# A change to a kernel

A Trainium2 kernel in Tile for eight cores. Each change is traced through the code before it is run; then its result is given, and at the end why.

## The inputs

From the reference program:

~~~python
kernel_name = 'mk_seq_preln_d1_jaxref_r4_b820ba'
~~~

The reference program's inputs, by name, type and shape, before any split over the cores:

~~~text
L0_attn_x: bfloat16 [4, 1024, 256]
L0_attn_wq: bfloat16 [256, 256]
L0_attn_bq: bfloat16 [256]
L0_attn_wk: bfloat16 [256, 256]
L0_attn_bk: bfloat16 [256]
L0_attn_wv: bfloat16 [256, 256]
L0_attn_bv: bfloat16 [256]
L0_attn_wo: bfloat16 [256, 256]
L0_attn_bo: bfloat16 [256]
L0_ffn_wqkv: bfloat16 [2, 256, 1536]
L0_ffn_q_scale: bfloat16 [2, 64]
L0_ffn_k_scale: bfloat16 [2, 64]
L0_ffn_wo: bfloat16 [2, 512, 256]
L0_ffn_ln_g: bfloat16 [2, 256]
L0_ffn_ln_b: bfloat16 [2, 256]
L0_ffn_w1: bfloat16 [2, 256, 1364]
L0_ffn_b1: bfloat16 [2, 1364]
L0_ffn_w2: bfloat16 [2, 682, 256]
L0_ffn_b2: bfloat16 [2, 256]
~~~

## The kernel

This version passes the check below. Lines that stand in the diff are not repeated here, as marked.

~~~python
import numpy as np
import ml_dtypes
import concourse.bass as bass
import concourse.tile as tile
from concourse import mybir
from concourse.libnrt import (
    PhysicalAddress,
    get_dma_mask_from_physical,
    logical_to_physical_core_id,
)
F32 = mybir.dt.float32
BF = mybir.dt.bfloat16
AF = mybir.ActivationFunctionType
OP = mybir.AluOpType
# ... lines 15 to 21 stand in the diff
    return {
        "L0_attn_x": (("core_a", "core_b"), None, None),
        "L0_attn_wq": (None, hb),
        "L0_attn_wk": (None, hb),
        "L0_attn_wv": (None, hb),
        "L0_attn_bq": (hb,),
        "L0_attn_bk": (hb,),
        "L0_attn_bv": (hb,),
    }
def _bf(a):
    return np.ascontiguousarray(a.astype(np.float32)).astype(ml_dtypes.bfloat16)
def _consts():
    p = np.arange(128)
    ident = np.eye(128)
    ones = np.full((128, 128), 1.0 / 256.0)
    blk = (p[:, None] // 32 == np.arange(4)[None, :]).astype(np.float64)
    one_col = np.ones((128, 128))
    key, qry = p[:, None], p[None, :]
    mask = np.concatenate([np.where(key >= qry, 0.0, -1e9), np.where(key <= qry, 0.0, -1e9)], axis=1)
    fixed = np.concatenate([ident, ones, blk, one_col, mask], axis=1)
    half = np.arange(0, 64, 2, dtype=np.float64)
    inv_freq = 1.0 / 10000.0 ** (half / 64.0)
    t = np.arange(-128, 512, dtype=np.float64)
    ang = inv_freq[:, None] * t[None, :]
    base = (half + 0.4 * 64) / (1.4 * 64)
    sc = base[:, None] ** ((t[None, :] - 192.0) / 64.0)
    tab = np.stack(
# ... lines 49 to 56 stand in the diff
def _peer(arm, rank):
    base = arm.logical - arm.logical % 8
    phys = logical_to_physical_core_id(base + rank, arm.node_id_4, trn_type="TRN2")
    pa = PhysicalAddress.from_phys(phys)
    return pa, get_dma_mask_from_physical(arm.pa.phys, phys)
def kernel(tc, ins, outs):
    nc = tc.nc
    V, A, P, T, S = nc.vector, nc.scalar, nc.gpsimd, nc.tensor, nc.sync
    x, out = ins["L0_attn_x"], outs[0]
    c_fix, c_tab, c_hsel, c_hm = _consts()
    d_fix = nc.inline_tensor(c_fix, "c_fix")
    d_tab = nc.inline_tensor(c_tab, "c_tab")
    d_hsel = nc.inline_tensor(c_hsel, "c_hsel")
    d_hm = nc.inline_tensor(c_hm, "c_hm")
    pid = S.partition_id()
    par = S.snap(pid % 2)
    from contextlib import ExitStack
# ... lines 74 to 84 stand in the diff
        return ps1.tile(shape or [128, 512], dt, name="pm", tag="m")
# ... lines 86 to 100 stand in the diff
    for n in ("attn_bq", "attn_bk", "attn_bo", "ffn_q_scale", "ffn_k_scale", "ffn_ln_g", "ffn_ln_b", "ffn_b2", "ffn_b1"):
        ap = ins["L0_" + n]
        size = int(np.prod(ap.shape))
        src = ap[:] if len(ap.shape) == 1 else ap[:, :].flatten()
        (P if n in ("attn_bq", "attn_bk") else S).dma_start(out=vrow[0:1, cur : cur + size], in_=src.unsqueeze(0))
        voff[n] = cur
# ... lines 107 to 113 stand in the diff
    xo = cp.tile([128, 5, 256], BF, name="xo")
    S.dma_start(out=xo[:, 0, :], in_=x[0, bass.ds(par * 384, 128), :])
    S.dma_start(
        out=xo[:, 1:5, :], in_=x[0, bass.ds(par * 512, 512), :].rearrange("(w p) d -> p w d", p=128)
    )
    xrow = cp.tile([1, 256], BF, name="xrow")
    S.dma_start(out=xrow[:], in_=x[0, bass.ds(par * 383, 1), :])
    woa = cp.tile([128, 2, 256], BF, name="woa")
    S.dma_start(out=woa[:], in_=ins["L0_attn_wo"][:, :].rearrange("(c p) d -> p c d", p=128))
    wqkv = cp.tile([128, 2, 2, 1536], BF, name="wqkv")
    wo = cp.tile([128, 2, 4, 256], BF, name="wo")
    w1 = cp.tile([128, 2, 2, 1364], BF, name="w1")
    w2 = cp.tile([128, 2, 6, 256], BF, name="w2")
    tab = cp.tile([128, 4, 640], BF, name="tab")
    S.dma_start(out=tab[:], in_=d_tab[:, :, :])
    for l in range(2):
        S.dma_start(out=wqkv[:, l], in_=ins["L0_ffn_wqkv"][l].rearrange("(c p) d -> p c d", p=128))
        S.dma_start(out=w1[:, l], in_=ins["L0_ffn_w1"][l].rearrange("(c p) d -> p c d", p=128))
        S.dma_start(out=wo[:, l], in_=ins["L0_ffn_wo"][l].rearrange("(c p) d -> p c d", p=128))
        S.dma_start(
            out=w2[:, l, 0:5], in_=ins["L0_ffn_w2"][l, 0:640, :].rearrange("(c p) d -> p c d", p=128)
        )
        S.dma_start(out=w2[0:42, l, 5], in_=ins["L0_ffn_w2"][l, 640:682, :])
    def col(dst, off, width=128, start=True, stop=True):
        T.matmul(dst, lhsT=vrow[0:1, off : off + width], rhs=onec[0:1, 0:1], start=start, stop=stop)
    ca = cp.tile([128, 4], F32, name="ca")
    pc = pm([128, 4])
    col(pc[:, 0:1], voff["attn_bq"])
    col(pc[:, 1:2], voff["attn_bk"])
    col(pc[:, 2:3], voff["attn_bo"])
    col(pc[:, 3:4], voff["attn_bo"] + 128)
    V.tensor_copy(out=ca[:], in_=pc[:])
    eps = cp.tile([128, 1], F32, name="eps")
# ... lines 147 to 177 stand in the diff
            T.matmul(pk[:], lhsT=wa[:, 1, c, :], rhs=zt[:, c, sl], start=c == 0, stop=c == 1)
        A.activation(out=kT[:, sl], in_=pk[:], func=AF.Identity, bias=ca[:, 1:2])
        pqq = pq()
        for c in range(2):
# ... lines 182 to 188 stand in the diff
            w = b * 4 + i
            for c in range(2):
                T.matmul(
                    pv[:, i, :], lhsT=zt[:, c, w * 128 : w * 128 + 128], rhs=wa[:, 2, c, :], start=c == 0, stop=c == 1
                )
        V.tensor_tensor(
            out=va[:, b * 4 : b * 4 + 4, :, 0:16],
            in0=pv[:].rearrange("p w (h d) -> p w h d", d=16),
            in1=bvb[:].rearrange("p (h d) -> p h d", d=16).unsqueeze(1).to_broadcast([128, 4, 8, 16]),
# ... lines 198 to 217 stand in the diff
                    channel_multiplier=-1,
                )
            for h in range(8):
                T.matmul(
                    po[:, h, :], lhsT=pe[:, h, :], rhs=va[:, kb, h, :], start=zero, stop=kb == kbs[-1],
                    skip_group_check=True,
                )
                zero = False
        rc = wk2.tile([128, 8], F32, name="rc")
        V.reciprocal(out=rc[:], in_=po[:, :, 16])
        on = wk2.tile([128, 8, 16], BF, name="on")
        V.tensor_tensor(
            out=on[:], in0=po[:, :, 0:16], in1=rc[:].unsqueeze(2).to_broadcast([128, 8, 16]), op=OP.mult
        )
        op_ = pm([128, 128], BF)
# ... lines 233 to 271 stand in the diff
                T.matmul(
                    pc[:, 2 * i + ab : 2 * i + ab + 1],
                    lhsT=qsx[0:1, i, l, ab].rearrange("p h d -> p (h d)"),
                    rhs=onec[0:1, 0:1], start=True, stop=True,
                )
        for i, n in enumerate(("ffn_ln_g", "ffn_ln_b", "ffn_b2")):
            for c in range(2):
                col(pc[:, 4 + 2 * i + c : 5 + 2 * i + c], voff[n] + l * 256 + c * 128)
        cl = cp.tile([128, 10], F32, name=f"cl{l}")
        V.tensor_copy(out=cl[:], in_=pc[:])
        lb = cp.tile([128, 2], BF, name=f"lb{l}")
        V.tensor_copy(out=lb[:], in_=cl[:, 6:8])
        pb = pm([128, 12])
        for i in range(12):
            o = (i // 6) * HID + (i % 6) * 128
            w = 128 if i % 6 < 5 else 42
            col(pb[0:w, i : i + 1], voff["ffn_b1"] + l * 1364 + o, w, True, False)
            for c in range(2):
                T.matmul(
                    pb[0:w, i : i + 1], lhsT=w1[:, l, c, o : o + w], rhs=lb[:, c : c + 1], start=False, stop=c == 1
                )
        b1 = cp.tile([128, 12], F32, name=f"b1{l}")
        for g in range(2):
            V.tensor_copy(out=b1[:, 6 * g : 6 * g + 5], in_=pb[:, 6 * g : 6 * g + 5])
            V.tensor_copy(out=b1[0:42, 6 * g + 5 : 6 * g + 6], in_=pb[0:42, 6 * g + 5 : 6 * g + 6])
        for c in range(2):
            V.tensor_scalar(out=w1[:, l, c, :], in0=w1[:, l, c, :], scalar1=cl[:, 4 + c : 5 + c], scalar2=None, op0=OP.mult)
        tcs = cp.tile([128, 2, 2, 640], BF, name=f"tc{l}")
        tss = cp.tile([128, 2, 2, 640], BF, name=f"ts{l}")
        for k in range(2):
            for ab in range(2):
                P.tensor_scalar(
                    out=tcs[:, ab, k, :], in0=tab[:, 2 * k, :], scalar1=cl[:, 2 * k + ab : 2 * k + ab + 1], scalar2=1.0,
                    op0=OP.mult, op1=OP.mult,
                )
                P.tensor_scalar(
                    out=tss[:, ab, k, :], in0=tab[:, 2 * k + 1, :], scalar1=cl[:, 2 * k + 1 - ab : 2 * k + 2 - ab],
                    scalar2=-1.0 if ab == 0 else 1.0, op0=OP.mult, op1=OP.mult,
                )
# ... lines 311 to 318 stand in the diff
        xc = wk2.tile([128, 2, n], BF, name="xc", tag=f"xc{n}")
        for c in range(2):
            V.tensor_tensor(out=xc[:, c, :], in0=src[c], in1=pmn[:], op=OP.subtract)
        sq = wk2.tile([128, 2, n], BF, name="lsq", tag=f"lsq{n}")
        V.tensor_tensor(out=sq[:], in0=xc[:], in1=xc[:], op=OP.mult)
        pvr = pm([128, n])
        for c in range(2):
            T.matmul(pvr[:], lhsT=ones, rhs=sq[:, c, :], start=c == 0, stop=c == 1)
        lr = wk2.tile([128, n], F32, name="lr", tag=f"lr{n}")
# ... lines 328 to 337 stand in the diff
                T.matmul(
# ... lines 339 to 364 stand in the diff
                pa, mask = _peer(arm, r ^ 1)
                n = 0
                for d, s_ in pairs:
# ... lines 368 to 558 stand in the diff
    ps = logical_to_physical_core_id(base + src, arm.node_id_4, trn_type="TRN2")
    pd = logical_to_physical_core_id(base + dst, arm.node_id_4, trn_type="TRN2")
    return bin(get_dma_mask_from_physical(ps, pd)).count("1")
~~~

## The check

Each version is built for the chip and then run in the instruction-level simulator with its race detector on. The run must end, and the outputs must be finite and agree with the reference within bounds. A version can fail by a data race, a semaphore race, a deadlock, NaN or inf, wrong values, a read of memory that it has not written, or a refusal by the build. The simulator fills memory that was never written with NaN and refuses most reads of bytes that still belong to an earlier tile. Tile gives a tile its slot at its first write; tiles of one tag take their slots in the order in which the code first writes them, while other ready work may be reordered; a deadlock over slots is found when the kernel is built. The race detector takes semaphore waits and drains, with what follows from them, as order. Queue order serves between TensorE's matmuls and transposes, except in the row-tile case below; on another engine it does not order a compute instruction's write after an earlier compute instruction's read, whatever the distance. It also counts as data races, when nothing orders them, two engines on one PSUM bank and 32-partition quadrant, reads included; two matmuls from different row tiles of one tiling mode into one bank and quadrant; and two Pool instructions in which different Q7 cores both read or both write the same 16 partitions, the cores being counted from each operand's start partition. A wait on an engine's compute instruction covers its earlier compute instructions. Most reads of SBUF or PSUM bytes last written under another tensor's name are refused, padding included.

## Change 1, to the kernel above

~~~diff
--- before.py
+++ after.py
@@ -15,7 +15,8 @@
 POOL = mybir.EngineType.Pool
 GROUPS = [list(range(8))]
 HID = 682
-NT = 641
+C0 = 32
+NT = C0 + 640
 LN2 = float(np.log(2.0))
 def input_shard_spec():
     hb = "hbm"
@@ -49,8 +50,7 @@
         [np.cos(ang) * sc * 8.0, np.sin(ang) * sc * 8.0, np.cos(ang) / sc, np.sin(ang) / sc], axis=1
     )
     tab = np.tile(tab, (4, 1, 1))
-    hsel = np.zeros((128, 8))
-    hsel[p, p // 16] = 1.0
+    hsel = np.stack([p % 32 < 16, p % 32 >= 16], axis=1)
     hm = np.zeros((8, 128, 1))
     hm[1::2] = 1.0
     return _bf(fixed), _bf(tab), hsel.astype(np.float32), hm.astype(np.float32)
@@ -74,11 +74,14 @@
     es = ExitStack()
     cp = es.enter_context(tc.sbuf_pool(name="const", bufs=1))
     wk2 = es.enter_context(tc.sbuf_pool(name="work", bufs=2))
-    wk3 = es.enter_context(tc.sbuf_pool(name="work3", bufs=3))
-    ps2 = es.enter_context(tc.psum_pool(name="ps2", bufs=2))
+    wk4 = es.enter_context(tc.sbuf_pool(name="work4", bufs=4))
+    psS = es.enter_context(tc.psum_pool(name="psS", bufs=1))
     ps1 = es.enter_context(tc.psum_pool(name="ps1", bufs=2))
-    def pS():
-        return ps2.tile([128, 2, 512], F32, name="pS", tag="S")
+    sp = psS.tile([128, 4, 2, 256], F32, name="sp")
+    turn = [0]
+    def half():
+        turn[0] ^= 1
+        return sp[:, :, turn[0], :]
     def pq(shape=None, dt=F32):
         return ps1.tile(shape or [128, 512], dt, name="pq", tag="q")
     def pm(shape=None, dt=F32):
@@ -86,15 +89,15 @@
     A.preload_act_table_set("natural_log_exp_and_others")
     xt = cp.tile([128, 8, 256], BF, name="xt")
     xv = x[0].rearrange("(w p) d -> p w d", p=128)
-    for j in range(4):
-        S.dma_start(out=xt[:, 2 * j : 2 * j + 2, :], in_=xv[:, 2 * j : 2 * j + 2, :])
     fix = cp.tile([128, 644], BF, name="fix")
-    S.dma_start(out=fix[:], in_=d_fix[:, :])
     ident, ones, blk, onec = fix[:, 0:128], fix[:, 128:256], fix[:, 256:260], fix[:, 260:388]
     maskt = fix[:, 388:644]
     wa = cp.tile([128, 3, 2, 128], BF, name="wa")
+    for j in range(4):
+        S.dma_start(out=xt[:, 2 * j : 2 * j + 2, :], in_=xv[:, 2 * j : 2 * j + 2, :])
+    A.dma_start(out=fix[:], in_=d_fix[:, :])
     for i, n in enumerate(("wq", "wk", "wv")):
-        P.dma_start(out=wa[:, i], in_=ins["L0_attn_" + n][:, :].rearrange("(c p) d -> p c d", p=128))
+        A.dma_start(out=wa[:, i], in_=ins["L0_attn_" + n][:, :].rearrange("(c p) d -> p c d", p=128))
     vrow = cp.tile([1, 5120], BF, name="vrow", tag="vg")
     voff = {}
     cur = 0
@@ -107,7 +110,7 @@
         cur += size
     bvb = cp.tile([128, 128], BF, name="bvb")
     P.dma_start(out=bvb[:], in_=ins["L0_attn_bv"][:].unsqueeze(0).to_broadcast([128, 128]))
-    hsel = cp.tile([128, 8], F32, name="hsel")
+    hsel = cp.tile([128, 2], F32, name="hsel")
     P.dma_start(out=hsel[:], in_=d_hsel[:, :])
     hm = cp.tile([128, 1], F32, name="hm")
     S.dma_start(out=hm[:], in_=d_hm[bass.ds(pid, 1), :, :].rearrange("o p f -> (o p) f"))
@@ -147,31 +150,33 @@
     V.memset(eps[:], 1e-5)
     rb = cp.tile([128, 1], F32, name="rb")
     V.memset(rb[:], 8.0 * LN2)
-    zt = cp.tile([128, 2, 1024], BF, name="zt")
-    for j in range(4):
-        mv = wk2.tile([128, 2, 2], F32, name="mv")
-        for i in range(2):
-            st = wk2.tile([128, 6], F32, name="st")
-            V.bn_stats(out=st[:], in_=xt[:, 2 * j + i, :])
-            V.bn_aggr(out=mv[:, i, :], in_=st[:])
-        rs = wk2.tile([128, 2], F32, name="rs")
-        A.activation(out=rs[:], in_=mv[:, :, 1], func=AF.Ln, bias=eps[:])
-        A.activation(out=rs[:], in_=rs[:], func=AF.Exp, scale=-0.5)
-        zp = pm([128, 2, 256], BF)
-        for i in range(2):
-            z = wk2.tile([128, 256], BF, name="z")
-            V.tensor_scalar(
-                out=z[:], in0=xt[:, 2 * j + i, :], scalar1=mv[:, i, 0:1], scalar2=rs[:, i : i + 1],
-                op0=OP.subtract, op1=OP.mult,
-            )
-            for c in range(2):
-                T.transpose(out=zp[:, c, i * 128 : i * 128 + 128], in_=z[:, c * 128 : c * 128 + 128], identity=ident)
-        V.tensor_copy(out=zt[:, :, j * 256 : j * 256 + 256], in_=zp[:])
-    kT = cp.tile([128, 1024], BF, name="kT", tag="kTs")
-    qv = cp.tile([128, 8, 1024], BF, name="qv", tag="big")
     va = cp.tile([128, 8, 8, 17], BF, name="va")
     P.memset(va[:], 1.0)
-    for b in range(2):
+    zt = cp.tile([128, 2, 1024], BF, name="zt")
+    kT = cp.tile([128, 1024], BF, name="kT")
+    qv = cp.tile([128, 2, 1024], BF, name="qv")
+    def prologue(b):
+        for j in (2 * b, 2 * b + 1):
+            mv = wk2.tile([128, 2, 2], F32, name="mv")
+            for i in range(2):
+                st = wk2.tile([128, 6], F32, name="st")
+                V.bn_stats(out=st[:], in_=xt[:, 2 * j + i, :])
+                V.bn_aggr(out=mv[:, i, :], in_=st[:])
+            rs = wk2.tile([128, 2], F32, name="rs")
+            A.activation(out=rs[:], in_=mv[:, :, 1], func=AF.Ln, bias=eps[:])
+            A.activation(out=rs[:], in_=rs[:], func=AF.Exp, scale=-0.5)
+            zp = pm([128, 2, 256], BF)
+            for i in range(2):
+                z = wk2.tile([128, 256], BF, name="z")
+                V.tensor_scalar(
+                    out=z[:], in0=xt[:, 2 * j + i, :], scalar1=mv[:, i, 0:1], scalar2=rs[:, i : i + 1],
+                    op0=OP.subtract, op1=OP.mult,
+                )
+                for c in range(2):
+                    T.transpose(
+                        out=zp[:, c, i * 128 : i * 128 + 128], in_=z[:, c * 128 : c * 128 + 128], identity=ident
+                    )
+            V.tensor_copy(out=zt[:, :, j * 256 : j * 256 + 256], in_=zp[:])
         sl = slice(b * 512, b * 512 + 512)
         pk = pq()
         for c in range(2):
@@ -182,7 +187,7 @@
             T.matmul(pqq[:], lhsT=wa[:, 0, c, :], rhs=zt[:, c, sl], start=c == 0, stop=c == 1)
         qt = wk2.tile([128, 512], BF, name="qt")
         V.tensor_scalar(out=qt[:], in0=pqq[:], scalar1=ca[:, 0:1], scalar2=0.25, op0=OP.add, op1=OP.mult)
-        for v in range(8):
+        for v in range(2):
             V.tensor_scalar(out=qv[:, v, sl], in0=qt[:], scalar1=hsel[:, v : v + 1], scalar2=None, op0=OP.mult)
         pv = pm([128, 4, 128])
         for i in range(4):
@@ -198,20 +203,21 @@
             op=OP.add,
         )
     ot_own = cp.tile([128, 1024], BF, name="ot_own")
-    for qi in range(8):
+    def attend_a(qi):
         po = pq([128, 8, 17])
         qs_ = slice(qi * 128, qi * 128 + 128)
         kbs = [qi] + list(range(qi))
         zero = True
         for kb in kbs:
-            s = pS()
-            for j in range(2):
-                T.matmul(
-                    s[:, j, :].rearrange("p (v q) -> p v q", v=4),
-                    lhsT=kT[:, kb * 128 : kb * 128 + 128], rhs=qv[:, 4 * j : 4 * j + 4, qs_], start=True, stop=True,
-                )
-            pe = wk3.tile([128, 8, 128], BF, name="pe")
-            A.activation(out=pe[:], in_=s[:].rearrange("p j (v q) -> p (j v) q", v=4), func=AF.Exp)
+            s = half()
+            for t in range(4):
+                rows = slice(32 * t, 32 * t + 32)
+                T.matmul(
+                    s[:, t, :].rearrange("p (e q) -> p e q", e=2), lhsT=kT[rows, kb * 128 : kb * 128 + 128],
+                    rhs=qv[rows, :, qs_], start=True, stop=True, tile_position=(32 * t, 0), skip_group_check=True,
+                )
+            pe = wk4.tile([128, 8, 128], BF, name="pe", tag="pex")
+            A.activation(out=pe[:].rearrange("p (t e) q -> p t (e q)", t=4), in_=s, func=AF.Exp)
             if kb == qi:
                 P.affine_select(
                     out=pe[:], in_=pe[:], pattern=[[0, 8], [1, 128]], compare_op=OP.is_ge, fill=0.0, base=0,
@@ -233,39 +239,55 @@
         T.transpose(out=op_[:], in_=on[:].rearrange("p h d -> p (h d)"), identity=ident)
         V.tensor_copy(out=ot_own[:, qs_], in_=op_[:])
     ot = cp.tile([128, 2, NT], BF, name="ot")
-    P.memset(ot[:], 0.0)
-    with tc.collective(replica_groups=GROUPS, shared_outs=[ot[:]], sems=1, alternate_barrier_sems=True) as cc:
-        (sem,) = cc.sems
-        for arm in tc.SwitchCoreId([POOL]):
-            r = arm.logical % 8
-            h = r % 2
-            own = {0: (slice(129, 641), slice(0, 512)), 1: (slice(0, 641), slice(383, 1024))}
-            n = 0
-            for dst in (r, r ^ 1):
-                pa, mask = _peer(arm, dst)
-                d, s_ = own[dst % 2]
-                cc.remote_dma(
-                    ot[:, h, d], ot_own[:, s_], remote_sem=sem, pid=pa.pnc, routing_id=pa.rid, dma_engine_mask=mask
-                )
-                back = _peer_mask(arm, dst, r)
-                n += back
-            cc.wait_inc(sem, n, acquire=[ot[:]])
+    P.memset(ot[:, :, 0 : C0 + 128], 0.0)
+    def exchange_a(piece):
+        w = 4 - piece
+        here = slice(C0 + 128 * w, C0 + 128 * w + 128)
+        shared = [ot[:, :, here]]
+        if piece == 0:
+            shared.append(ot[:, :, C0 : C0 + 128])
+        if piece == 1:
+            shared.append(ot[:, :, 0:C0])
+        with tc.collective(replica_groups=GROUPS, shared_outs=shared, sems=1, alternate_barrier_sems=True) as cc:
+            (sem,) = cc.sems
+            for arm in tc.SwitchCoreId([POOL]):
+                r = arm.logical % 8
+                h = r % 2
+                def parts(dst):
+                    g = w - 1 + 4 * (dst % 2)
+                    out_ = [(here, slice(128 * g, 128 * g + 128))]
+                    if piece == 0 and dst % 2:
+                        out_.append((slice(C0, C0 + 128), slice(384, 512)))
+                    if piece == 1 and dst % 2:
+                        out_.append((slice(0, C0), slice(384 - C0, 384)))
+                    return out_
+                n = 0
+                for dst in (r ^ 1, r):
+                    pa, mask = _peer(arm, dst)
+                    for d, s_ in parts(dst):
+                        cc.remote_dma(
+                            ot[:, h, d], ot_own[:, s_], remote_sem=sem, pid=pa.pnc, routing_id=pa.rid,
+                            dma_engine_mask=mask,
+                        )
+                    n += _peer_mask(arm, dst, r) * len(parts(r))
+                cc.wait_inc(sem, n, acquire=shared)
     lc = []
     qsx = cp.tile([1, 2, 2, 2, 4, 32], BF, name="qsx")
-    for i, n in enumerate(("ffn_q_scale", "ffn_k_scale")):
-        P.tensor_copy(
-            out=qsx[:, i].rearrange("p l a h d -> p (l a) h d"),
-            in_=vrow[0:1, voff[n] : voff[n] + 128].rearrange("p (g d) -> p g d", d=32).unsqueeze(2).to_broadcast([1, 4, 4, 32]),
-        )
     wp = cp.tile([128, 2, 2, 4, 2, 4, 32], BF, name="wp")
-    for l in range(2):
+    def layer_constants(l):
+        if l == 0:
+            for i, n in enumerate(("ffn_q_scale", "ffn_k_scale")):
+                P.tensor_copy(
+                    out=qsx[:, i].rearrange("p l a h d -> p (l a) h d"),
+                    in_=vrow[0:1, voff[n] : voff[n] + 128].rearrange("p (g d) -> p g d", d=32)
+                    .unsqueeze(2).to_broadcast([1, 4, 4, 32]),
+                )
         for c in range(2):
             for ab in range(2):
                 V.tensor_copy(
                     out=wp[:, l, c, :, ab],
                     in_=wqkv[:, l, c, 0:1024].rearrange("p (g h a d) -> p g h a d", g=4, h=4, a=2)[:, :, :, ab, :],
                 )
-    for l in range(2):
         pc = pm([128, 10])
         for i, n in enumerate(("ffn_q_scale", "ffn_k_scale")):
             for ab in range(2):
@@ -311,8 +333,7 @@
         lc.append((cl, b1, tcs, tss))
     x1 = cp.tile([128, 2, NT], BF, name="x1")
     u0 = cp.tile([128, 2, NT], BF, name="u0")
-    spans = [(0, 129)] + [(129 + 128 * i, 128) for i in range(4)]
-    def lnorm(src, dst, t0, n, tag):
+    def lnorm(src, dst, n):
         pmn = pm([128, n])
         for c in range(2):
             T.matmul(pmn[:], lhsT=ones, rhs=src[c], start=c == 0, stop=c == 1)
@@ -328,10 +349,9 @@
         A.activation(out=lr[:], in_=pvr[:], func=AF.Ln, bias=eps[:])
         lr2 = wk2.tile([128, n], BF, name="lr2", tag=f"lr2{n}")
         A.activation(out=lr2[:], in_=lr[:], func=AF.Exp, scale=-0.5)
-        V.tensor_tensor(
-            out=dst[:, :, t0 : t0 + n], in0=xc[:], in1=lr2[:].unsqueeze(1).to_broadcast([128, 2, n]), op=OP.mult
-        )
-    for wi, (t0, n) in enumerate(spans):
+        V.tensor_tensor(out=dst, in0=xc[:], in1=lr2[:].unsqueeze(1).to_broadcast([128, 2, n]), op=OP.mult)
+    def join_a(w):
+        t0, n = (C0 - 1, 129) if w == 0 else (C0 + 128 * w, 128)
         py = pq([128, 2, n])
         for c in range(2):
             for k in range(2):
@@ -339,26 +359,34 @@
                     py[:, c, :], lhsT=woa[:, k, c * 128 : c * 128 + 128], rhs=ot[:, k, t0 : t0 + n],
                     start=k == 0, stop=False,
                 )
-            if wi == 0:
+            if w == 0:
                 T.matmul(py[:, c, 0:1], lhsT=xrow[0:1, c * 128 : c * 128 + 128], rhs=onec[0:1, 0:1], start=False, stop=False)
                 T.matmul(py[:, c, 1:129], lhsT=xo[:, 0, c * 128 : c * 128 + 128], rhs=ident, start=False, stop=True)
             else:
-                T.matmul(py[:, c, :], lhsT=xo[:, wi, c * 128 : c * 128 + 128], rhs=ident, start=False, stop=True)
-            A.activation(out=x1[:, c, t0 : t0 + n], in_=py[:, c, :], func=AF.Identity, bias=ca[:, 2 + c : 3 + c])
-        lnorm([x1[:, c, t0 : t0 + n] for c in range(2)], u0, t0, n, "a")
-    V.tensor_scalar(out=u0[:, :, 0:129], in0=u0[:, :, 0:129], scalar1=hm[:], scalar2=None, op0=OP.mult)
+                T.matmul(py[:, c, :], lhsT=xo[:, w, c * 128 : c * 128 + 128], rhs=ident, start=False, stop=True)
+            V.tensor_scalar(
+                out=x1[:, c, t0 : t0 + n], in0=py[:, c, :], scalar1=ca[:, 2 + c : 3 + c], scalar2=None, op0=OP.add
+            )
+        lnorm([x1[:, c, t0 : t0 + n] for c in range(2)], u0[:, :, t0 : t0 + n], n)
+        if w == 0:
+            V.tensor_scalar(
+                out=u0[:, :, t0 : t0 + n], in0=u0[:, :, t0 : t0 + n], scalar1=hm[:], scalar2=None, op0=OP.mult
+            )
     vb = []
     for i in range(5):
         t = cp.tile([128, 8, 65], BF, name=f"vb{i}")
-        P.memset(t[:], 1.0)
+        P.memset(t[:, :, 64:65], 1.0)
         if i == 0:
             P.tensor_scalar(out=t[:, :, 64], in0=t[:, :, 64], scalar1=hm[:], scalar2=1.0, op0=OP.mult, op1=OP.mult)
         vb.append(t)
     xout = cp.tile([128, 4, 256], BF, name="xout")
+    gath = cp.tile([128, 8, 4, 256], BF, name="gath")
     def sh(u, t0, n):
         return [u[:, 0, t0 : t0 + n], u[:, 1, t0 - 1 : t0 - 1 + n]]
     def pair_send(pairs):
-        with tc.collective(replica_groups=GROUPS, shared_outs=[d for d, _ in pairs], sems=1, alternate_barrier_sems=True) as cc:
+        with tc.collective(
+            replica_groups=GROUPS, shared_outs=[d for d, _ in pairs], sems=1, alternate_barrier_sems=True
+        ) as cc:
             (sem,) = cc.sems
             for arm in tc.SwitchCoreId([POOL]):
                 r = arm.logical % 8
@@ -368,191 +396,256 @@
                     cc.remote_dma(d, s_, remote_sem=sem, pid=pa.pnc, routing_id=pa.rid, dma_engine_mask=mask)
                     n += _peer_mask(arm, r ^ 1, r)
                 cc.wait_inc(sem, n, acquire=[d for d, _ in pairs])
-    u = u0
-    for l in range(2):
+    kr = [None] * 5
+    uns = [cp.tile([128, 2, NT], BF, name=f"ua{l}") for l in range(2)]
+    def project(l, u, w):
         cl, b1, tcs, tss = lc[l]
-        un = cp.tile([128, 2, NT], BF, name=f"ua{l}")
-        kr = [None] * 5
-        for w in range(5):
-            t0 = 1 + 128 * w
-            k0 = 1 if w == 0 else 0
-            h = sh(u, t0, 128)
-            qs_sb = wk2.tile([128, 2, 2, 2, 128], BF, name="qs_sb")
-            for k in range(k0, 2):
-                pt = pq([128, 2, 2, 128])
+        t0 = C0 + 128 * w
+        k0 = 1 if w == 0 else 0
+        h = sh(u, t0, 128)
+        qs_sb = wk2.tile([128, 2, 2, 2, 128], BF, name="qs_sb")
+        for k in range(k0, 2):
+            pt = pm([128, 2, 2, 128])
+            for ab in range(2):
+                for hg in range(2):
+                    for c in range(2):
+                        lt = wp[:, l, c, 2 * k + hg, ab].rearrange("p h d -> p (h d)")
+                        T.matmul(pt[:, ab, hg, :], lhsT=lt, rhs=h[c], start=c == 0, stop=c == 1)
+            A.copy(out=qs_sb[:, :, k], in_=pt[:])
+        ks = slice(k0, 2)
+        sq = wk2.tile([128, 2, 2, 2, 128], BF, name="sq")
+        V.tensor_tensor(out=sq[:, :, ks], in0=qs_sb[:, :, ks], in1=qs_sb[:, :, ks], op=OP.mult)
+        pss = pm([128, 2, 2, 4])
+        for k in range(k0, 2):
+            for hg in range(2):
                 for ab in range(2):
-                    for hg in range(2):
-                        for c in range(2):
-                            lt = wp[:, l, c, 2 * k + hg, ab].rearrange("p h d -> p (h d)")
-                            T.matmul(pt[:, ab, hg, :], lhsT=lt, rhs=h[c], start=c == 0, stop=c == 1)
-                A.copy(out=qs_sb[:, :, k], in_=pt[:])
-            ks = slice(k0, 2)
-            sq = wk2.tile([128, 2, 2, 2, 128], BF, name="sq")
-            V.tensor_tensor(out=sq[:, :, ks], in0=qs_sb[:, :, ks], in1=qs_sb[:, :, ks], op=OP.mult)
-            pss = pm([128, 2, 2, 4])
-            for k in range(k0, 2):
-                for hg in range(2):
-                    for ab in range(2):
-                        T.matmul(pss[:, k, hg, :], lhsT=sq[:, ab, k, hg, :], rhs=blk, start=ab == 0, stop=ab == 1)
-            rr = wk2.tile([128, 2, 2, 4], F32, name="rr")
-            V.tensor_scalar(out=rr[:, ks], in0=pss[:, ks], scalar1=1e-24, scalar2=None, op0=OP.max)
-            A.activation(out=rr[:, ks], in_=rr[:, ks], func=AF.Ln, scale=65536.0)
-            rbf = wk2.tile([128, 2, 2, 4, 32], BF, name="rbf")
-            A.activation(out=rbf[:, ks].rearrange("p k g h d -> p (k g h) d"), in_=rr[:, ks].rearrange("p k g h -> p (k g h)").unsqueeze(2).to_broadcast([128, 8 * (2 - k0), 32]), func=AF.Exp, scale=-0.5, bias=rb[:])
-            prb = pm([128, 2, 2, 128], BF)
-            for k in range(k0, 2):
-                for hg in range(2):
-                    T.transpose(
-                        out=prb[:, k, hg, :], in_=rbf[:, k, hg].rearrange("p h d -> p (h d)"), identity=ident
+                    T.matmul(pss[:, k, hg, :], lhsT=sq[:, ab, k, hg, :], rhs=blk, start=ab == 0, stop=ab == 1)
+        rr = wk2.tile([128, 2, 2, 4], F32, name="rr")
+        V.tensor_scalar(out=rr[:, ks], in0=pss[:, ks], scalar1=1e-24, scalar2=None, op0=OP.max)
+        A.activation(out=rr[:, ks], in_=rr[:, ks], func=AF.Ln, scale=65536.0)
+        rbf = wk2.tile([128, 2, 2, 4, 32], BF, name="rbf")
+        A.activation(
+            out=rbf[:, ks].rearrange("p k g h d -> p (k g h) d"),
+            in_=rr[:, ks].rearrange("p k g h -> p (k g h)").unsqueeze(2).to_broadcast([128, 8 * (2 - k0), 32]),
+            func=AF.Exp, scale=-0.5, bias=rb[:],
+        )
+        prb = pm([128, 2, 2, 128], BF)
+        for k in range(k0, 2):
+            for hg in range(2):
+                T.transpose(out=prb[:, k, hg, :], in_=rbf[:, k, hg].rearrange("p h d -> p (h d)"), identity=ident)
+        qn = wk2.tile([128, 2, 2, 2, 128], BF, name="qn")
+        t1 = wk2.tile([128, 2, 2, 2, 128], BF, name="t1")
+        t2 = wk2.tile([128, 2, 2, 2, 128], BF, name="t2", tag="sq")
+        qr = wk4.tile([128, 2, 2, 2, 128], BF, name="qr")
+        ts_ = slice(128 * w, 128 * w + 128)
+        nk = 2 - k0
+        for ab in range(2):
+            V.tensor_tensor(out=qn[:, ab, ks], in0=qs_sb[:, ab, ks], in1=prb[:, ks], op=OP.mult)
+        for ab in range(2):
+            V.tensor_tensor(
+                out=t1[:, ab, ks], in0=qn[:, ab, ks],
+                in1=tcs[:, ab, ks, ts_].unsqueeze(2).to_broadcast([128, nk, 2, 128]), op=OP.mult,
+            )
+            V.tensor_tensor(
+                out=t2[:, ab, ks], in0=qn[:, 1 - ab, ks],
+                in1=tss[:, ab, ks, ts_].unsqueeze(2).to_broadcast([128, nk, 2, 128]), op=OP.mult,
+            )
+        V.tensor_tensor(out=qr[:, :, ks], in0=t1[:, :, ks], in1=t2[:, :, ks], op=OP.add)
+        kr[w] = qr
+        pvv = pm()
+        for c in range(2):
+            T.matmul(pvv[:], lhsT=h[c], rhs=wqkv[:, l, c, 1024:1536], start=c == 0, stop=c == 1)
+        A.copy(out=vb[w][:, :, 0:64], in_=pvv[:].rearrange("p (h d) -> p h d", d=64))
+    def attend_b(l, u, w):
+        un = uns[l]
+        t0 = C0 + 128 * w
+        qr = kr[w]
+        on = wk2.tile([128, 8, 64], BF, name="onb")
+        for g in range(2):
+            s = half()
+            for b in range(2):
+                for ab in range(2):
+                    for hp in range(4):
+                        rows = slice(32 * hp, 32 * hp + 32)
+                        T.matmul(
+                            s[:, hp, 128 * b : 128 * b + 128], lhsT=kr[w - 1 + b][rows, ab, 1, g, :],
+                            rhs=qr[rows, ab, 0, g, :], start=ab == 0 and b == 0, stop=False,
+                            tile_position=(32 * hp, 0), skip_group_check=True,
+                        )
+            for hp in range(4):
+                T.matmul(s[:, hp, :], lhsT=ident, rhs=maskt, start=False, stop=True, skip_group_check=True)
+            pex = wk4.tile([128, 4, 2, 128], BF, name="pex")
+            A.activation(out=pex[:].rearrange("p h b i -> p h (b i)"), in_=s, func=AF.Exp)
+            po = pq([128, 4, 65])
+            for hp in range(4):
+                for b in range(2):
+                    T.matmul(
+                        po[:, hp, :], lhsT=pex[:, hp, b, :], rhs=vb[w - 1 + b][:, 4 * g + hp, :],
+                        start=b == 0, stop=b == 1,
                     )
-            qn = wk2.tile([128, 2, 2, 2, 128], BF, name="qn")
-            t1 = wk2.tile([128, 2, 2, 2, 128], BF, name="t1")
-            t2 = wk2.tile([128, 2, 2, 2, 128], BF, name="t2")
-            qr = wk3.tile([128, 2, 2, 2, 128], BF, name="qr", tag="qr")
-            ts_ = slice(128 * w, 128 * w + 128)
-            for ab in range(2):
-                V.tensor_tensor(out=qn[:, ab, ks], in0=qs_sb[:, ab, ks], in1=prb[:, ks], op=OP.mult)
-            for ab in range(2):
-                nk = 2 - k0
-                V.tensor_tensor(
-                    out=t1[:, ab, ks], in0=qn[:, ab, ks],
-                    in1=tcs[:, ab, ks, ts_].unsqueeze(2).to_broadcast([128, nk, 2, 128]), op=OP.mult,
-                )
-                V.tensor_tensor(
-                    out=t2[:, ab, ks], in0=qn[:, 1 - ab, ks],
-                    in1=tss[:, ab, ks, ts_].unsqueeze(2).to_broadcast([128, nk, 2, 128]), op=OP.mult,
-                )
-                V.tensor_tensor(out=qr[:, ab, ks], in0=t1[:, ab, ks], in1=t2[:, ab, ks], op=OP.add)
-            kr[w] = qr
-            pvv = pm()
-            for c in range(2):
-                T.matmul(pvv[:], lhsT=h[c], rhs=wqkv[:, l, c, 1024:1536], start=c == 0, stop=c == 1)
-            A.copy(out=vb[w][:, :, 0:64], in_=pvv[:].rearrange("p (h d) -> p h d", d=64))
-            if w == 0:
-                continue
-            pex = wk2.tile([128, 4, 2, 2, 128], BF, name="pex")
-            for hh in range(2):
-                s = pS()
-                sv = s[:].rearrange("p j (g b i) -> p j g b i", g=2, b=2)
-                for g in range(2):
-                    for b in range(2):
-                        for j in range(2):
-                            hp = 2 * hh + j
-                            rows = slice(32 * hp, 32 * hp + 32)
-                            for ab in range(2):
-                                T.matmul(
-                                    sv[:, j, g, b, :], lhsT=kr[w - 1 + b][rows, ab, 1, g, :],
-                                    rhs=qr[rows, ab, 0, g, :], start=ab == 0 and g == 0 and b == 0, stop=False,
-                                    tile_position=(32 * hp, 0), skip_group_check=True,
-                                )
-                for j in range(2):
-                    T.matmul(
-                        s[:, j, :].rearrange("p (g m) -> p g m", g=2), lhsT=ident,
-                        rhs=maskt.unsqueeze(1).to_broadcast([128, 2, 256]), start=False, stop=True, skip_group_check=True,
-                    )
-                A.activation(
-                    out=pex[:, 2 * hh : 2 * hh + 2].rearrange("p j g b i -> p j (g b i)"), in_=s[:], func=AF.Exp
-                )
-            on = wk2.tile([128, 8, 64], BF, name="onb")
-            for g in range(2):
-                po = pq([128, 4, 65])
-                for hp in range(4):
-                    for b in range(2):
-                        T.matmul(
-                            po[:, hp, :], lhsT=pex[:, hp, g, b, :], rhs=vb[w - 1 + b][:, 4 * g + hp, :],
-                            start=b == 0, stop=b == 1,
-                        )
-                rc = wk2.tile([128, 4], F32, name="rcb")
-                V.reciprocal(out=rc[:], in_=po[:, :, 64])
-                V.tensor_tensor(
-                    out=on[:, 4 * g : 4 * g + 4, :], in0=po[:, :, 0:64],
-                    in1=rc[:].unsqueeze(2).to_broadcast([128, 4, 64]), op=OP.mult,
-                )
-            pot = pm([128, 4, 128], BF)
-            onf = on[:].rearrange("p h d -> p (h d)")
-            for c in range(4):
-                T.transpose(out=pot[:, c, :], in_=onf[:, c * 128 : c * 128 + 128], identity=ident)
-            oT = wk2.tile([128, 4, 128], BF, name="oT")
-            A.copy(out=oT[:], in_=pot[:])
-            py = pm([128, 2, 128])
-            for c in range(2):
-                for k in range(4):
-                    T.matmul(
-                        py[:, c, :], lhsT=wo[:, l, k, c * 128 : c * 128 + 128], rhs=oT[:, k, :], start=k == 0, stop=k == 3
-                    )
-            V.tensor_tensor(out=un[:, :, t0 : t0 + 128], in0=py[:], in1=u[:, :, t0 : t0 + 128], op=OP.add)
+            rc = wk2.tile([128, 4], F32, name="rcb")
+            V.reciprocal(out=rc[:], in_=po[:, :, 64])
+            V.tensor_tensor(
+                out=on[:, 4 * g : 4 * g + 4, :], in0=po[:, :, 0:64],
+                in1=rc[:].unsqueeze(2).to_broadcast([128, 4, 64]), op=OP.mult,
+            )
+        pot = pq([128, 4, 128], BF)
+        onf = on[:].rearrange("p h d -> p (h d)")
+        for c in range(4):
+            T.transpose(out=pot[:, c, :], in_=onf[:, c * 128 : c * 128 + 128], identity=ident)
+        oT = wk2.tile([128, 4, 128], BF, name="oT")
+        A.copy(out=oT[:], in_=pot[:])
+        py = pq([128, 2, 128])
+        for c in range(2):
+            for k in range(4):
+                T.matmul(
+                    py[:, c, :], lhsT=wo[:, l, k, c * 128 : c * 128 + 128], rhs=oT[:, k, :], start=k == 0, stop=k == 3
+                )
+        V.tensor_tensor(out=un[:, :, t0 : t0 + 128], in0=py[:], in1=u[:, :, t0 : t0 + 128], op=OP.add)
+    def send_shift(l):
         rx = cp.tile([128, 32], BF, name=f"rx{l}")
-        pair_send([(rx[:], un[:, 1, NT - 32 : NT])])
-        V.tensor_scalar(out=un[:, 1, 128:129], in0=rx[:, 31:32], scalar1=hm[:], scalar2=None, op0=OP.mult)
-        hn = cp.tile([128, 2, 512], BF, name=f"hn{l}", tag="hn")
-        for w in range(4):
-            lnorm(sh(un, 129 + 128 * w, 128), hn, 128 * w, 128, "b")
-        if l == 1:
-            sres = cp.tile([128, 2, 512], BF, name="sres", tag="kTs")
-            for c in range(2):
-                V.scalar_tensor_tensor(
-                    out=sres[:, c, :], in0=un[:, c, 129:641], scalar=cl[:, 8 + c : 9 + c], in1=x1[:, c, 129:641],
-                    op0=OP.add, op1=OP.add,
-                )
-        gt = cp.tile([128, 6, 512], BF, name=f"gt{l}", tag="vg")
+        pair_send([(rx[:], uns[l][:, 1, NT - 32 : NT])])
+        V.tensor_scalar(
+            out=uns[l][:, 1, C0 + 127 : C0 + 128], in0=rx[:, 31:32], scalar1=hm[:], scalar2=None, op0=OP.mult
+        )
+    hn = [cp.tile([128, 2, 512], BF, name=f"hn{l}", tag="hn") for l in range(2)]
+    gt = [None, None]
+    u2 = cp.tile([128, 2, NT], BF, name="u2")
+    sres = cp.tile([128, 2, 512], BF, name="sres")
+    def ffn_norm(l, hf):
+        lnorm(sh(uns[l], C0 + 128 + 256 * hf, 256), hn[l][:, :, 256 * hf : 256 * hf + 256], 256)
+    def ffn_gate(l, hf):
+        cl, b1, _, _ = lc[l]
+        own = slice(256 * hf, 256 * hf + 256)
+        if gt[l] is None:
+            gt[l] = cp.tile([128, 6, 512], BF, name=f"gt{l}", tag="vg")
         for i in range(6):
             n = 128 if i < 5 else 42
-            pab = pS()
-            for g in range(2):
+            pab = sp[:, i % 4]
+            for g in (1, 0):
                 o = g * HID + i * 128
                 for c in range(2):
-                    T.matmul(pab[0:n, g, :], lhsT=w1[:, l, c, o : o + n], rhs=hn[:, c, :], start=c == 0, stop=c == 1)
-            ge = wk2.tile([128, 512], BF, name="ge")
+                    T.matmul(
+                        pab[0:n, g, :], lhsT=w1[:, l, c, o : o + n], rhs=hn[l][:, c, own], start=g == 1 and c == 0,
+                        stop=c == 1, skip_group_check=True,
+                    )
+            ge = wk2.tile([128, 256], BF, name="ge")
             A.activation(out=ge[0:n, :], in_=pab[0:n, 1, :], func=AF.Gelu, bias=b1[0:n, 6 + i : 7 + i])
             V.scalar_tensor_tensor(
-                out=gt[0:n, i, :], in0=pab[0:n, 0, :], scalar=b1[0:n, i : i + 1], in1=ge[0:n, :], op0=OP.add, op1=OP.mult
-            )
-        if l == 0:
-            u2 = cp.tile([128, 2, NT], BF, name="u2")
-            for c in range(2):
-                py = pq()
-                for i in range(6):
-                    n = 128 if i < 5 else 42
-                    T.matmul(
-                        py[:], lhsT=w2[0:n, l, i, c * 128 : c * 128 + 128], rhs=gt[0:n, i, :], start=i == 0, stop=i == 5
-                    )
-                V.scalar_tensor_tensor(
-                    out=u2[:, c, 129:641], in0=py[:], scalar=cl[:, 8 + c : 9 + c], in1=un[:, c, 129:641],
-                    op0=OP.add, op1=OP.add,
-                )
-            rh = [cp.tile([128, 129], BF, name=f"rh{c}") for c in range(2)]
-            pair_send([(rh[c][:], u2[:, c, 512:641]) for c in range(2)])
-            for c in range(2):
-                V.tensor_scalar(out=u2[:, c, 0:129], in0=rh[c][:], scalar1=hm[:], scalar2=None, op0=OP.mult)
-            u = u2
-        else:
-            for w in range(4):
-                py = pq([128, 256])
-                for i in range(6):
-                    n = 128 if i < 5 else 42
-                    T.matmul(
-                        py[:], lhsT=gt[0:n, i, w * 128 : w * 128 + 128], rhs=w2[0:n, l, i, :], start=i == 0, stop=i == 5
-                    )
-                    if i == 0:
-                        for c in range(2):
-                            T.matmul(
-                                py[:, c * 128 : c * 128 + 128], lhsT=sres[:, c, w * 128 : w * 128 + 128], rhs=ident,
-                                start=False, stop=False, skip_group_check=True,
-                            )
-                A.copy(out=xout[:, w, :], in_=py[:])
-    gath = cp.tile([128, 8, 4, 256], BF, name="gath", tag="big")
+                out=gt[l][0:n, i, own], in0=pab[0:n, 0, :], scalar=b1[0:n, i : i + 1], in1=ge[0:n, :],
+                op0=OP.add, op1=OP.mult,
+            )
+    def ffn_out0(hf):
+        own = slice(256 * hf, 256 * hf + 256)
+        loc = slice(C0 + 128 + 256 * hf, C0 + 384 + 256 * hf)
+        for c in range(2):
+            py = pq([128, 256])
+            for i in range(6):
+                n = 128 if i < 5 else 42
+                T.matmul(
+                    py[:], lhsT=w2[0:n, 0, i, c * 128 : c * 128 + 128], rhs=gt[0][0:n, i, own], start=i == 0, stop=i == 5
+                )
+            V.scalar_tensor_tensor(
+                out=u2[:, c, loc], in0=py[:], scalar=lc[0][0][:, 8 + c : 9 + c], in1=uns[0][:, c, loc],
+                op0=OP.add, op1=OP.add,
+            )
+    def final_residual():
+        for c in range(2):
+            V.scalar_tensor_tensor(
+                out=sres[:, c, :], in0=uns[1][:, c, C0 + 128 : NT], scalar=lc[1][0][:, 8 + c : 9 + c],
+                in1=x1[:, c, C0 + 128 : NT], op0=OP.add, op1=OP.add,
+            )
+    def ffn_out1(hf):
+        for w in (2 * hf, 2 * hf + 1):
+            py = pq([128, 256])
+            for i in range(6):
+                n = 128 if i < 5 else 42
+                T.matmul(
+                    py[:], lhsT=gt[1][0:n, i, w * 128 : w * 128 + 128], rhs=w2[0:n, 1, i, :], start=i == 0, stop=i == 5
+                )
+                if i == 0:
+                    for c in range(2):
+                        T.matmul(
+                            py[:, c * 128 : c * 128 + 128], lhsT=sres[:, c, w * 128 : w * 128 + 128], rhs=ident,
+                            start=False, stop=False, skip_group_check=True,
+                        )
+            A.copy(out=xout[:, w, :], in_=py[:])
+    ov = out[:, :, :].rearrange("b (h w p) d -> p (b h) w d", h=2, p=128)
+    def gather(hf):
+        ws = slice(2 * hf, 2 * hf + 2)
+        with tc.collective(
+            replica_groups=GROUPS, shared_outs=[gath[:, :, ws]], sems=1, alternate_barrier_sems=True
+        ) as cc:
+            (sem,) = cc.sems
+            for arm in tc.SwitchCoreId([POOL]):
+                r = arm.logical % 8
+                pa, mask = _peer(arm, 0)
+                cc.remote_dma(gath[:, r, ws], xout[:, ws], remote_sem=sem, pid=pa.pnc, routing_id=pa.rid, dma_engine_mask=mask)
+                if r == 0:
+                    cc.wait_inc(sem, sum(_peer_mask(arm, q, 0) for q in range(8)), acquire=[gath[:, :, ws]])
+        for w, eng in ((2 * hf, S), (2 * hf + 1, A)):
+            eng.dma_start(out=ov[:, :, w], in_=gath[:, :, w])
+    prologue(0)
+    attend_a(3)
+    prologue(1)
+    layer_constants(0)
+    attend_a(7)
+    exchange_a(0)
+    attend_a(6)
+    attend_a(2)
+    exchange_a(1)
+    join_a(4)
+    join_a(3)
+    attend_a(5)
+    attend_a(1)
+    exchange_a(2)
+    join_a(0)
+    project(0, u0, 4)
+    join_a(2)
+    project(0, u0, 3)
+    attend_a(4)
+    attend_a(0)
+    exchange_a(3)
+    attend_b(0, u0, 4)
+    join_a(1)
+    send_shift(0)
+    project(0, u0, 2)
+    attend_b(0, u0, 3)
+    project(0, u0, 1)
+    attend_b(0, u0, 2)
+    project(0, u0, 0)
     P.memset(gath[:], 0.0)
-    with tc.collective(replica_groups=GROUPS, shared_outs=[gath[:]], sems=1, alternate_barrier_sems=True) as cc:
-        (sem,) = cc.sems
-        for arm in tc.SwitchCoreId([POOL]):
-            r = arm.logical % 8
-            pa, mask = _peer(arm, 0)
-            cc.remote_dma(gath[:, r], xout[:], remote_sem=sem, pid=pa.pnc, routing_id=pa.rid, dma_engine_mask=mask)
-            if r == 0:
-                cc.wait_inc(sem, sum(_peer_mask(arm, q, 0) for q in range(8)), acquire=[gath[:]])
-    S.dma_start(
-        out=out[:, :, :].rearrange("b (h w p) d -> p (b h) w d", h=2, p=128), in_=gath[:]
-    )
+    layer_constants(1)
+    ffn_norm(0, 1)
+    attend_b(0, u0, 1)
+    ffn_norm(0, 0)
+    ffn_gate(0, 1)
+    ffn_out0(1)
+    rh = cp.tile([128, 2, 160], BF, name="rh")
+    pair_send([(rh[:, c, :], u2[:, c, NT - 160 : NT]) for c in range(2)])
+    ffn_gate(0, 0)
+    A.preload_act_table_set("natural_log_exp_and_others")
+    project(1, u2, 4)
+    ffn_out0(0)
+    V.tensor_scalar(out=u2[:, :, 0 : C0 + 128], in0=rh[:], scalar1=hm[:], scalar2=None, op0=OP.mult)
+    project(1, u2, 3)
+    attend_b(1, u2, 4)
+    send_shift(1)
+    project(1, u2, 2)
+    attend_b(1, u2, 3)
+    project(1, u2, 1)
+    attend_b(1, u2, 2)
+    project(1, u2, 0)
+    ffn_norm(1, 1)
+    attend_b(1, u2, 1)
+    ffn_norm(1, 0)
+    final_residual()
+    ffn_gate(1, 1)
+    ffn_out1(1)
+    gather(1)
+    ffn_gate(1, 0)
+    ffn_out1(0)
+    gather(0)
     es.close()
 def _peer_mask(arm, src, dst):
     base = arm.logical - arm.logical % 8
~~~

### Trace

1. Hunks in order.
   - Constants: `NT = C0 + 640` = 672; `hsel` becomes [128,2].
   - Pools: `wk4`, and one PSUM tile `sp` [128,4,2,256] handed out by `half()`; tags q and m stay.
   - Loads move to the ScalarE queue.
   - The prologue becomes a function; `kT` and `qv` [128,2,1024] lose their shared tags.
   - `attend_a` uses four row tiles.
   - The exchange becomes four collectives.
   - `layer_constants`, `join_a`, `project`, `attend_b`, `send_shift` and the ffn parts become functions.
   - The gather is split in two; a call list at the end sets the order.

2. PSUM space. `sp` is 4·2·256·4 = 8192 B, four banks; q and m with two slots each are four more. Eight of eight. For `sp[:, t, half, :]` the stride of t is 512 fp32, so index t is bank t, and the halves are columns 0–255 and 256–511 of it.

3. Do row tiles collide in `attend_a`? Rows `32*t` write `s[:, t, :]`, bank t only: t=0 bank 0, t=3 bank 3. `attend_b` puts rows `32*hp` in bank hp. No bank of `sp` ever sees two row tiles. The ident/mask matmul and the ffn matmuls use all 128 rows, another tiling mode, and follow in queue order.

4. Accumulation bits. In `attend_a` each start=True clears all of bank t, including the bits of the other half; that half's group is complete, since writes of one tile's bank keep code order on the TensorE queue. In `attend_b`, (b=0, ab=0) starts; (b=1, ab=0) has start False and meets clear bits. The Trainium skill's PSUM page says a matmul without first_mm overwrites where the bit is clear, so columns 128–255 are fresh; ab=1 and the mask add. In `ffn_gate`, g=1 c=0 clears bank i%4 and g=0 c=0 overwrites. For i=5 n is 42, and quadrants 0–1 are both cleared and written. Correct.

5. ScalarE reads one half while TensorE fills the other half of the same banks: a conflict? Both belong to tile `sp`, and Tile serializes two engines on one bank within a tensor. The cost is overlap only. In `ffn_gate` VectorE needs `ge` from ScalarE, so those two reads of a bank are also ordered.

6. Values in `attend_a`. `hsel` columns select p%32<16 and ≥16; rows 32t hold heads 2t and 2t+1, so e gives head 2t+e. The output `"p (t e) q -> p t (e q)"` puts it at `pe[:, 2t+e]`, matching `va[:, kb, h, :]`. The operand start partitions 0/32/64/96 agree with `tile_position`.

7. Exchange. Piece 0 has w=4, `here` 544:672, g=3 or 7; `attend_a(3)` and `(7)` come before it. Piece 1 needs blocks 2 and 6, piece 2 blocks 1 and 5, piece 3 blocks 0 and 4; the call list has each pair beforehand. The odd core's halo is tokens 384–511 into 32:160 (block 3, piece 0) and 352–383 into 0:32 (block 2, piece 1). `attend_a(7)` follows `prologue(1)`.

8. Counts: each core receives `len(parts(r))` DMAs from each of two sources, and n adds `_peer_mask(arm, dst, r) * len(parts(r))`. An odd core in piece 0 gets two from each and counts two. The wait equals the increments. The memset of 0:160 lies within the `shared` lists of pieces 0 and 1, so the remote writes are ordered behind it. Even cores keep zeros there.

9. Column bounds. `join_a(0)` reads 31:160, all written. `project(0, u0, 4)` reads 543:672, and needs joins 4 and 3; project 3 needs joins 3 and 2; project 2 needs joins 2 and 1; each precedes. `project(…, 0)` reads from column 31. `attend_b(0, u0, 4)` uses `kr[3]`, ready.

10. Layer 0 tail. `send_shift(0)` sends 640:672, written by `attend_b(0, u0, 4)`, and fills column 159. `ffn_norm(0, 1)` reads 415:672, from attends 2, 3 and 4, all earlier; `ffn_norm(0, 0)` follows attend 1. `ffn_out0(1)` fills 416:672, and `rh` sends 512:672, which are tokens 352–511 of that half, landing at 0:160. `project(1, u2, 4)` reads 543:672, and project 3 comes after `ffn_out0(0)`.

11. Slots. `qr` has four: `project(0, u0, 0)` takes the slot of window 4, whose reader `attend_b(0, u0, 4)` is earlier. `project(1, u2, 4)` takes that of window 3, last read in attend 4/3; windows 3, 2 and 1 of layer 1 likewise. Tag vg: `gt[0]` is first written after `layer_constants(1)`, the last reader of `vrow`; `gt[1]` follows `ffn_out0(0)`. Tag hn: `hn[1]` is written after `ffn_gate(0, 0)`. `sq`/`t2` alternate on two slots. In tags q and m every release depends only on earlier work. No cycle.

12. SBUF, near the limit, in bytes with 32 B padding.
    - Const, inputs and weights: 4096+1312+1536+10240+256+2560+512+1024+12288+4096+10912+6144+5120 = 60096.
    - Const, attention: zt, kT, qv, va, ot_own, ot = 17152; qsx, wp, tables 30720.
    - Const, rest: five NT tiles 13440; vb 5280; xout, gath, hn, sres 22528; small ones 1248. Sum 150464.
    - work: about 42128 (layer norm tags 14544, qs_sb/sq/qn/t1 16384, the others 11200).
    - work4: 8192+8192 = 16384.
    - Total 208976, against about 208 KiB. It fits by about 4016.

13. Gather. `gath` is memset whole; each half's collective names its own window slice, and the output DMAs read `gath[:, :, w]` of the finished half, disjoint from the other half's remote writes. Core 0 counts eight sources. Only r==0 waits, but the others read nothing that is sent to them. Output views are [128,8,256] on both sides.

14. Engines. ScalarE may issue DMAs; Pool touches no PSUM; `vb` column 64 is memset and columns 0:64 are written by `A.copy` before `attend_b` reads. The VectorE add in `join_a` takes one PSUM input and writes SBUF.

15. Weighing. No fault was found. The riskiest access is the shared-bank halves of `sp`, closed by `start=ab == 0 and b == 0` together with bank tracking within one tile; after that come the nine collectives with their barriers. A pass is forecast.

Verdict before the run: it passes the check (chance of passing: 73 in 100).

### Result

The version passed the check.

## Why change 1 passed

A near version read memory that it had not written, or went out of bounds:

~~~text
concourse.bass_interp.WorkerFailure: Worker process crashed during simulation: 1 (exit code 1), 2 (exit code 1), 4 (exit code 1), 5 (exit code 1), 6 (exit code 1), 7 (exit code 1), 8 (exit code 1)
Worker 1 raised RuntimeError: Attempt to read data for sbuf tensor u0_185 (id: 33) accessed memory that's partially uninitialized
(The other workers' errors are in this exception's `raised`, and on stderr.)
~~~

From that version to this one:

~~~diff
--- before.py
+++ after.py
@@ -608,7 +608,7 @@
     exchange_a(3)
     attend_b(0, u0, 4)
+    join_a(1)
     send_shift(0)
     project(0, u0, 2)
-    join_a(1)
     attend_b(0, u0, 3)
     project(0, u0, 1)
~~~

The easiest place to break is the one-column shift in `sh`: `u[:, 1, t0 - 1 : t0 - 1 + n]`. Each `project` therefore reads one column of the window before its own.

For w=2, t0 = 32 + 256 = 288, so `project(0, u0, 2)` reads columns 288 to 415 of chunk 0 and 287 to 414 of chunk 1. `join_a(2)` writes 288:416. Column 287 comes only from `join_a(1)`, which writes 160:288.

In the passing version `join_a(1)` stands after `attend_b(0, u0, 4)` and before `project(0, u0, 2)`, so Tile sees the write first and makes the read wait.

The near version called `join_a(1)` after `project(0, u0, 2)`. When that read was traced, nothing had written column 287, so there was no producer to wait for. Its run stopped with "Attempt to read data for sbuf tensor u0_185 ... partially uninitialized". The message names the tensor but not the reader. `project(0, u0, 2)` is the likely one, since it is the only u0 reader for which the differing lines move a write to after the read.

The deciding rule is the check's: most reads of memory never written are refused.

On a chip. No chip run of this version is shown, and a pass in the simulator leaves that open.

The trace in hindsight. The forecast was right. Step 9 decided it: "project 2 needs joins 2 and 1; each precedes" is the exact condition that the near version broke.

Step 12 is false in one term. "layer norm tags 14544" should be 14592: with 32 B padding the sets for n = 128, 129 and 256 take 1792, 1920 and 3584 B, and two slots double 7296. So work is 42176, not "42128"; the total is 209024, not "208976"; and it fits by about 3,800, not "4016". The conclusion stands.

Step 15 calls the `sp` halves the riskiest access. The pass settles for the simulator the bank sharing, slots, space and collective counts of steps 2 to 13.

To carry over. When stages are reordered into a hand-written call list, work out the column range that each call reads, a one-column shift into the neighbouring window included, and check that the call writing its first column comes earlier in the list.
